# Conditioned transformer block with linear attention and a routed mixture of experts

A Trainium2 kernel in raw Bass, and a series of changes to it. Each change is traced through the code, then its result is given.

The kernel runs four batches of 512 tokens through a modulated norm, rotary linear attention, a residual and a second modulated norm, then routes each token to 8 of 64 experts beside one shared expert. Each engine runs its own instruction stream, with a batch loop whose parts are skewed against each other, and only counted semaphores order one engine against another. After routing, the feed-forward part walks 208 tiles of 128 rows in rounds of four: 16 shared tiles, loaded and stored by the sync engine, and then 192 expert tiles, which gpsimd gathers and scatter-adds. Buffers rotate by tile (`xg` and `ids` by four, `yb`, `iT`, `act` and `inter` by two), and eight PSUM banks are reused under semaphores such as `s_T`, `s_G`, `s_d` and `s_y`. In the end gpsimd adds the two accumulators `acc[0]` and `acc[1]`, and the sync engine writes the output.

## The inputs

The reference program's inputs, by name, type and shape:

~~~text
L0_attn_X: float32 [4, 512, 512]
L0_attn_W_in: float32 [1536, 512]
L0_attn_b_in: float32 [1536]
L0_attn_W_out: float32 [512, 512]
L0_attn_b_out: float32 [512]
L0_ffn_gate_w: float32 [64, 512]
L0_ffn_gu_w: float32 [64, 256, 512]
L0_ffn_dp_w: float32 [64, 512, 128]
L0_ffn_sh_gate_w: float32 [128, 512]
L0_ffn_sh_up_w: float32 [128, 512]
L0_ffn_sh_down_w: float32 [512, 128]
L0_ffn_sh_gate1_w: float32 [1, 512]
L0_c: float32 [4, 512]
L0_wmod: float32 [512, 3072]
~~~

## The kernel

This version passes the check below. Parts that the changes do not touch are left out, as marked.

~~~python
from contextlib import ExitStack
import numpy as np
import concourse.bass as bass
from concourse import mybir
ALU = mybir.AluOpType
ACT = mybir.ActivationFunctionType
F32 = mybir.dt.float32
BF16 = mybir.dt.bfloat16
I32 = mybir.dt.int32
U32 = mybir.dt.uint32
P = 128
BATCH = 4
SEQ = 512
D = 512
KC = D // P
TPB = SEQ // P
TOKENS = BATCH * SEQ
TILES = TOKENS // P
ROT = D // 2
HALF = ROT // 2
EXPERTS = 64
TOPK = 8
INNER = 128
EV = EXPERTS + 1
GU = 2 * INNER
WROW = KC * GU + D
WSLOTS = 4
SLOT_COLS = TOKENS // P
PAD_ID = TOKENS
ROWS = TOKENS + P
EXPERT_TILES = TOKENS * TOPK // P + EXPERTS
FLAT = TILES + EXPERT_TILES
ROUND = 4
SHARED_ROUNDS = TILES // ROUND
ROUNDS = FLAT // ROUND
DUMMY_COL = EV * SLOT_COLS
NMOD = 6
MODC = NMOD * KC
LN_EPS = 1e-5
NEG = -3.0e38
C_ID, C_TRI, C_TRI65, C_IOTA, C_FLAT = 0, 128, 256, 256 + EV, 256 + EV + EXPERTS
C_TOK = C_FLAT + FLAT
CONSTS = C_TOK + TILES
class Tally:
    def __init__(self, sem, start=0):
        self.sem, self.start, self.n = sem, start, 0
    def mark(self, ins):
        ins.then_inc(self.sem, 1)
        self.n += 1
        return self.start + self.n
def build(nc, x_in, w_in, b_col, b_row, w_out, bout_col, gates, experts, c_t, w_mod, tables, rope_rows,
          rope_cols, out):
    slots = nc.dram_tensor("slot_table", [P * EXPERTS * SLOT_COLS, 2], I32)
    h2_rows = nc.dram_tensor("h2_rows", [ROWS, D], F32)
    acc = [nc.dram_tensor(f"ffn_sum{i}", [ROWS, D], F32) for i in range(2)]
    mod_rows = nc.dram_tensor("mod_rows", [MODC * BATCH, P], F32)
    ctx = ExitStack()
    with ctx:
        def sb(name, shape, dt=F32):
            return ctx.enter_context(nc.sbuf_tensor(name, shape, dt))
        def sem(name):
            return ctx.enter_context(nc.semaphore(name))
# ... lines 63 to 164 left out
        bank = [ctx.enter_context(nc.psum_tensor(f"bank{i}", [P, 512], F32)) for i in range(8)]
# ... lines 166 to 262 left out
        def x_at(g):
            return x[:, bass.ds(g * D, D)]
        def mod_row(m, b):
            v = mod_view[m, bass.ds(b, 1), :, :].rearrange("o c f -> (o c) f")
            return v.unsqueeze(0).to_broadcast([P, KC, P])
        def apart(eng):
            eng.nop(nofuse=True)
        block = ctx.enter_context(nc.Block())
        @block.sync
        def _(sp):
# ... lines 273 to 291 left out
            sp.wait_ge(s_modw, 16)
            def load_rows_a(b):
                for m in range(3):
                    sp.dma_start(rows_a[:, m, :].rearrange("p (c f) -> p c f", c=KC), mod_row(m, b)).then_inc(s_rows_a, 16)
            def load_rows_b(b):
                for m in range(2):
                    sp.dma_start(rows_b[:, m, :].rearrange("p (c f) -> p c f", c=KC), mod_row(3 + m, b)).then_inc(s_rows_b, 16)
            load_rows_a(0)
            load_rows_b(0)
            for b in range(BATCH):
# ... lines 302 to 305 left out
            sp.dma_start(acc[0][TOKENS:ROWS, :], zrow[:, :]).then_inc(s_zero, 16)
            sp.dma_start(acc[1][:, :].rearrange("(g p) d -> p g d", p=P),
                         zrow[:, :].unsqueeze(1).to_broadcast([P, ROWS // P, D])).then_inc(s_zero, 16)
            sp.wait_ge(s_woa, KC)
            sp.wait_ge(s_res, TPB)
            load_rows_a(1)
            def round_sp(b, last):
                sp.wait_ge(s_h2, TPB * (b + 1))
                apart(sp)
                sp.dma_start(h2_view[bass.ds(b, 1)].rearrange("o p i d -> (o p) i d"), h2[:, :, :]).then_inc(s_h2w, 16)
                if not last:
                    load_rows_b(b + 1)
            with sp.Fori(0, BATCH - 2) as b:
                round_sp(b, False)
                sp.wait_ge(s_woa, KC * (b + 2))
                apart(sp)
                sp.wait_ge(s_res, TPB * (b + 2))
                apart(sp)
                load_rows_a(b + 2)
            round_sp(BATCH - 2, False)
            round_sp(BATCH - 1, True)
            def load_w(e):
                slot = wqkv[:, bass.ds((e & (WSLOTS - 1)) * WROW, WROW)] if not isinstance(e, int) else \
                    wqkv[:, (e % WSLOTS) * WROW:(e % WSLOTS + 1) * WROW]
                sp.dma_start(slot, ex_view[bass.ds(e, 1)].rearrange("o p w -> (o p) w")).then_inc(s_w, 16)
            sp.wait_ge(s_q, KC * BATCH)
            sp.wait_ge(s_kv, 2 * TPB * BATCH)
            for e in range(WSLOTS):
                if e:
                    sp.wait_ge(s_w, 16 * e)
                load_w(e)
            sp.wait_ge(s_h2w, 16 * BATCH)
            sp.wait_ge(s_zero, 48)
            def load_shared(t, s):
                if not (isinstance(t, int) and t < 4):
                    sp.wait_ge(s_T, t - 3)
                    apart(sp)
                sp.dma_start(xg[s], h2_tile[bass.ds(t, 1)].rearrange("o p d -> (o p) d")).then_inc(s_xs[s], 16)
            def store_shared(t, s):
                sp.wait_ge(s_y, t + 1)
                apart(sp)
                sp.dma_start(acc_tile[0][bass.ds(t, 1)].rearrange("o p d -> (o p) d"), yb[s % 2]).then_inc(s_ss[s % 2], 16)
            load_shared(0, 0)
            load_shared(1, 1)
            load_shared(2, 2)
            load_shared(3, 3)
            with sp.Fori(0, SHARED_ROUNDS - 1) as r:
                for s in range(ROUND):
                    store_shared(r * ROUND + s, s)
                    load_shared(r * ROUND + s + 4, s)
            for s in range(ROUND):
                store_shared(TILES - ROUND + s, s)
            sp.wait_ge(s_plan, 2)
            with sp.Fori(WSLOTS, EV) as e:
                done = sp.value_load(cum_i[0:1, bass.ds(e - WSLOTS, 1)], min_val=0, max_val=FLAT)
                sp.wait_ge(s_d, done)
                apart(sp)
                sp.wait_ge(s_w, 16 * e)
                apart(sp)
                load_w(e)
            def load_sums(b):
                if b >= 2:
                    sp.wait_ge(s_fo, TPB * (b - 1))
                sp.dma_start(fa[b % 2], acc_view[0][b]).then_inc(s_fl[b % 2], 16)
                sp.dma_start(fb[b % 2], acc_view[1][b]).then_inc(s_fl[b % 2], 16)
            sp.wait_ge(s_sc[0], 16 * (EXPERT_TILES // 2))
            sp.wait_ge(s_sc[1], 16 * (EXPERT_TILES // 2))
            load_sums(0)
            load_sums(1)
            for b in range(BATCH):
                sp.wait_ge(s_fo, TPB * (b + 1))
                sp.dma_start(out_view[b], x_tiles[:, b * TPB:(b + 1) * TPB, :]).then_inc(s_out, 16)
                if b + 2 < BATCH:
                    load_sums(b + 2)
            sp.wait_ge(s_out, 16 * BATCH)
        @block.gpsimd
        def _(pool):
            pool.memset(tbl[:, :, :], 0).then_inc(s_pres, 1)
            pool.memset(zrow[:, :], 0.0).then_inc(s_fill, 1)
# ... lines 385 to 387 left out
            PRES = 2 * TPB
            def residual(b):
                t = Tally(s_pres, PRES * b + 1)
                for i in range(TPB):
                    g = x_at(b * TPB + i)
                    pool.wait_ge(s_rows_a, 48 * (b + 1))
                    pool.wait_ge(s_xn, TPB * b + i + 1)
                    if i:
                        pool.wait_ge(s_res, TPB * b + i)
                    elif not (isinstance(b, int) and b == 0):
                        pool.wait_ge(s_res, TPB * b)
                    apart(pool)
                    a = t.mark(pool.tensor_tensor(pool_t, xn[:, i, :], rows_a[:, 1, :], ALU.mult))
                    c = t.mark(pool.tensor_tensor(g, g, rows_a[:, 2, :], ALU.add))
                    pool.wait_ge(s_pres, c)
                    apart(pool)
                    pool.tensor_tensor(g, g, pool_t, ALU.add).then_inc(s_res, 1)
            def finish_h2(b):
                for i in range(TPB):
                    pool.wait_ge(s_h2m, TPB * b + i + 1)
                    pool.tensor_tensor(h2[:, i, :], h2[:, i, :], rows_b[:, 1, :], ALU.add).then_inc(s_h2, 1)
            def scatter(b):
                for i in range(TPB):
                    pool.wait_ge(s_place, TPB * b + i + 1)
                    apart(pool)
                    for k in range(TOPK):
                        pool.indirect_dma_start(
                            out=slots[:, :], out_offset=bass.IndirectOffsetOnAxis(ap=place[:, i, k:k + 1], axis=0),
                            in_=pay[:, i, k, :], in_offset=None).then_inc(s_scat, 16)
            residual(0)
            pool.wait_ge(s_prefill, 16)
            with pool.Fori(0, BATCH - 1) as b:
                residual(b + 1)
                finish_h2(b)
                scatter(b)
            finish_h2(BATCH - 1)
            scatter(BATCH - 1)
            pool.wait_ge(s_scat, 16 * TOPK * TILES)
            pool.dma_start(tbl[:, SLOT_COLS:EV * SLOT_COLS, :], slots[:, :].rearrange("(p c) w -> p c w", p=P)).then_inc(s_tbl, 16)
            pool.wait_ge(s_tbl, 16)
            pool.wait_ge(s_plan, 2)
            def gather(t, r, s):
                col = pool.value_load(plan[0:1, 0, bass.ds(t, 1)], min_val=0, max_val=DUMMY_COL)
                if not (isinstance(t, int) and t < TILES + 4):
                    pool.wait_ge(s_sc[s % 2], 32 * (r - SHARED_ROUNDS) + 16 * (s // 2) - 16)
                pool.tensor_copy(ids[s][:, :], tbl[:, bass.ds(col, 1), :].rearrange("p o w -> p (o w)")).then_inc(s_ids, 1)
                pool.wait_ge(s_ids, t - TILES + 1)
                pool.wait_ge(s_T, t - 3)
                apart(pool)
                pool.indirect_dma_start(
                    out=xg[s], out_offset=None, in_=h2_rows[:, :],
                    in_offset=bass.IndirectOffsetOnAxis(ap=ids[s][:, 0:1], axis=0)).then_inc(s_xg[s], 16)
            def add_rows(t, r, s):
                pool.wait_ge(s_y, t + 1)
                pool.wait_ge(s_sc[s % 2], 32 * (r - SHARED_ROUNDS) + 16 * (s // 2))
                apart(pool)
                pool.indirect_dma_start(
                    out=acc[s % 2][:, :], out_offset=bass.IndirectOffsetOnAxis(ap=ids[s][:, 0:1], axis=0),
                    in_=yb[s % 2], in_offset=None, compute_op=ALU.add).then_inc(s_sc[s % 2], 16)
            gather(TILES, SHARED_ROUNDS, 0)
            gather(TILES + 1, SHARED_ROUNDS, 1)
            pool.wait_ge(s_ss[0], 16 * (TILES // 2))
            pool.wait_ge(s_ss[1], 16 * (TILES // 2))
            with pool.Fori(SHARED_ROUNDS, ROUNDS - 1) as r:
                for s in range(ROUND):
                    n = s + 2
                    gather(r * ROUND + n, r + n // ROUND, n % ROUND)
                    add_rows(r * ROUND + s, r, s)
            for s in range(ROUND):
                t = (ROUNDS - 1) * ROUND + s
                if t + 2 < FLAT:
                    gather(t + 2, ROUNDS - 1, s + 2)
                add_rows(t, ROUNDS - 1, s)
            for g in range(TILES):
                b, i = divmod(g, TPB)
                pool.wait_ge(s_fl[b % 2], 32 * (b // 2 + 1))
                pool.tensor_tensor(fa[b % 2][:, i, :], fa[b % 2][:, i, :], fb[b % 2][:, i, :], ALU.add).then_inc(s_fs, 1)
        @block.scalar
        def _(sc):
            sc.wait_ge(s_small, 48)
            sc.activation(silu_c[:, :], cT[:, :], ACT.Silu).then_inc(s_silu, 1)
            def take_root(b, n):
                sc.wait_ge(s_var[n], b + 1)
                sc.activation(root[:, n, :], var[:, n, :], ACT.Sqrt).then_inc(s_root[n], 1)
            def norm1(b):
                take_root(b, 0)
                sc.wait_ge(s_mv, b + 1)
                if not (isinstance(b, int) and b == 0):
                    sc.wait_ge(s_tpA, KC * b)
                    sc.wait_ge(s_res, TPB * b)
                for i in range(TPB):
                    sc.activation(xn[:, i, :], x_at(b * TPB + i), ACT.Identity, bias=shift[:, i:i + 1],
                                  scale=rstd[:, i:i + 1]).then_inc(s_xn, 1)
            def attend(b):
                sc.wait_ge(s_modv, 3)
                if not (isinstance(b, int) and b == 0):
                    sc.wait_ge(s_q, KC * b)
                    sc.wait_ge(s_kv, 2 * TPB * b)
                for c in range(KC):
                    sc.wait_ge(s_tpA, KC * b + c + 1)
                    sc.activation(hT[:, c, :], bank[c % 2][:, :], ACT.Identity,
                                  bias=modc[:, bass.ds(c * BATCH + b, 1)],
                                  scale=scale_a[:, bass.ds(c * BATCH + b, 1)]).then_inc(s_hT, 1)
                for i in range(TPB):
                    sc.wait_ge(s_kro, TPB * b + i + 1)
                    if i == 0 and not (isinstance(b, int) and b == 0):
                        sc.wait_ge(s_rn, b)
                    if i or not (isinstance(b, int) and b == 0):
                        sc.wait_ge(s_ksq, TPB * b + i)
                    sc.activation(square_junk, kb, ACT.Square, accum_out=ksq[:, i:i + 1]).then_inc(s_ksq, 1)
                take_root(b, 2)
                if not (isinstance(b, int) and b == 0):
                    sc.wait_ge(s_o, TPB * b)
                for c in range(KC):
                    sc.wait_ge(s_q, KC * b + c + 1)
                    sc.activation(qT[:, c, :], bank[4 + c % 2][:, :], ACT.Identity,
                                  bias=bqc[:, c:c + 1]).then_inc(s_qT, 1)
            def norm2(b):
                if not (isinstance(b, int) and b == 0):
                    sc.wait_ge(s_tpC, KC * b)
                    sc.wait_ge(s_h2w, 16 * b)
                take_root(b, 1)
                sc.wait_ge(s_mv2, b + 1)
                for i in range(TPB):
                    sc.activation(h2[:, i, :], x_at(b * TPB + i), ACT.Identity, bias=shift2[:, i:i + 1],
                                  scale=rstd2[:, i:i + 1]).then_inc(s_xn2, 1)
            def route(b):
                if not (isinstance(b, int) and b == 0):
                    sc.wait_ge(s_g, TPB * b)
                for c in range(KC):
                    sc.wait_ge(s_tpC, KC * b + c + 1)
                    sc.activation(h2T[:, c, :], bank[c % 2][:, :], ACT.Copy).then_inc(s_h2T, 1)
                if not (isinstance(b, int) and b == 0):
                    sc.wait_ge(s_place, TPB * b)
                for i in range(TPB):
                    sc.wait_ge(s_top, TPB * b + i + 1)
                    sc.activation(etop[:, i, :], topv[:, i, :], ACT.Exp, bias=ntop[:, i:i + 1],
                                  accum_out=esum[:, i:i + 1]).then_inc(s_ex, 1)
                    sc.activation(esh[:, i:i + 1], logit[:, i, 0:1], ACT.Exp, scale=-1.0).then_inc(s_ex, 1)
            norm1(0)
            attend(0)
            with sc.Fori(0, BATCH - 1) as b:
                norm1(b + 1)
                norm2(b)
                attend(b + 1)
                route(b)
            norm2(BATCH - 1)
            route(BATCH - 1)
            def take_x(t, s):
                sc.wait_ge(s_T, t + 1)
                if not (isinstance(t, int) and t < 2):
                    sc.wait_ge(s_G, t - 1)
                sc.activation(h2T[:, 2 + s % 2, :], bank[s % 2][:, :], ACT.Copy).then_inc(s_xT, 1)
            def silu(t, s):
                sc.wait_ge(s_G, t + 1)
                if not (isinstance(t, int) and t < 2):
                    sc.wait_ge(s_in, t - 1)
                sc.activation(act[s % 2][:, :], bank[2 + s % 2][:, 0:INNER], ACT.Silu).then_inc(s_sl, 1)
            def round_act(r, last=False):
                for s in range(ROUND):
                    if not (last and s == ROUND - 1):
                        take_x(r * ROUND + s + 1, s + 1)
                    silu(r * ROUND + s, s)
            take_x(0, 0)
            round_act(0)
            with sc.Fori(1, ROUNDS - 1) as r:
                round_act(r)
            round_act(ROUNDS - 1, last=True)
        @block.vector
        def _(ve):
            def step(t, ins):
                ve.wait_ge(t.sem, t.mark(ins))
# ... lines 560 to 566 left out
            def one_over_root(t, n, to):
                step(t, ve.reciprocal(to, root[:, n, :]))
                step(t, ve.tensor_tensor(corr[:, n, :], to, to, ALU.mult))
                step(t, ve.tensor_tensor(corr[:, n, :], corr[:, n, :], var[:, n, :], ALU.mult))
                step(t, ve.tensor_scalar(corr[:, n, :], corr[:, n, :], -0.5, 1.5, ALU.mult, ALU.add))
            def stats1(b):
                t = Tally(s_vl, (2 * TPB + 5) * b)
                if not (isinstance(b, int) and b == 0):
                    ve.wait_ge(s_xn, TPB * b)
                    ve.wait_ge(s_mv, b)
                for i in range(TPB):
                    a = t.mark(ve.bn_stats(stats[:, i, :], x_at(b * TPB + i)))
                for i in range(TPB):
                    ve.wait_ge(s_vl, a - TPB + 1 + i)
                    apart(ve)
                    c = t.mark(ve.bn_aggr(mean_var[:, i, :], stats[:, i, :]))
                ve.wait_ge(s_vl, c)
                ve.tensor_scalar(var[:, 0, :], mean_var[:, :, 1], LN_EPS, None, ALU.add).then_inc(s_var[0], 1)
                ve.wait_ge(s_root[0], b + 1)
                one_over_root(t, 0, rstd[:, :])
                step(t, ve.tensor_tensor(rstd[:, :], rstd[:, :], corr[:, 0, :], ALU.mult))
                ve.scalar_tensor_tensor(out=shift[:, :], in0=mean_var[:, :, 0], scalar=-1.0, in1=rstd[:, :],
                                        op0=ALU.mult, op1=ALU.mult).then_inc(s_mv, 1)
# ... lines 590 to 613 left out
            VA = TPB * 6 + 4 + 5
            def attend(b):
                t = Tally(s_va, VA * b)
                for i in range(TPB):
                    ve.wait_ge(s_kv, 2 * TPB * b + 2 * i + 1)
                    if i or not (isinstance(b, int) and b == 0):
                        ve.wait_ge(s_ksq, TPB * b + i)
                        ve.wait_ge(s_kvp, TPB * b + i)
                    t.mark(ve.tensor_tensor(kb, bank[2][:, :], bias_kv[:, 0, :], ALU.add))
                    ve.wait_ge(s_va, t.start + t.n)
                    ve.nop().then_inc(s_kvr, 1)
                    t.mark(ve.tensor_tensor(rope_t[:, 0:HALF], kb[:, HALF:ROT], ksin[:, i, 0:HALF], ALU.mult))
                    c = t.mark(ve.tensor_tensor(rope_t[:, HALF:ROT], kb[:, 0:HALF], ksin[:, i, HALF:ROT], ALU.mult))
                    ve.wait_ge(s_va, c)
                    step(t, ve.tensor_tensor(kb[:, 0:ROT], kb[:, 0:ROT], kcos[:, i, :], ALU.mult))
                    step(t, ve.tensor_tensor(kb[:, 0:ROT], kb[:, 0:ROT], rope_t[:, 0:ROT], ALU.add))
                    ve.nop().then_inc(s_kro, 1)
                    ve.wait_ge(s_kv, 2 * TPB * b + 2 * i + 2)
                    step(t, ve.tensor_tensor(vb, bank[3][:, :], bias_kv[:, 1, :], ALU.add))
                    ve.nop().then_inc(s_kvr, 1)
                    if i == 0 and not (isinstance(b, int) and b == 0):
                        ve.wait_ge(s_as, b)
                    ve.tensor_tensor(kv[:, i, :], kb, vb, ALU.mult).then_inc(s_kvp, 1)
                ve.wait_ge(s_ksq, TPB * (b + 1))
                ve.tensor_scalar(var[:, 2, :], ksq[:, :], 1e-24, None, ALU.max).then_inc(s_var[2], 1)
                ve.wait_ge(s_root[2], b + 1)
                if not (isinstance(b, int) and b == 0):
                    ve.wait_ge(s_rn, b)
                    ve.wait_ge(s_as, b)
                one_over_root(t, 2, krn[:, :])
                ve.tensor_tensor(krn[:, :], krn[:, :], corr[:, 2, :], ALU.mult).then_inc(s_rn, 1)
                ve.wait_ge(s_qT, KC * b + 2)
                if not (isinstance(b, int) and b == 0):
                    ve.wait_ge(s_qro, 2 * b)
                t.mark(ve.tensor_tensor(rope_q[0], qT[:, 1, :], qsin[:, :], ALU.mult))
                c = t.mark(ve.tensor_tensor(rope_q[1], qT[:, 0, :], qsin[:, :], ALU.mult))
                ve.wait_ge(s_va, c)
                t.mark(ve.tensor_tensor(qT[:, 0, :], qT[:, 0, :], qcos[:, :], ALU.mult))
                c = t.mark(ve.tensor_tensor(qT[:, 1, :], qT[:, 1, :], qcos[:, :], ALU.mult))
                ve.wait_ge(s_va, c)
                ve.tensor_tensor(qT[:, 0, :], qT[:, 0, :], rope_q[0], ALU.subtract).then_inc(s_qro, 1)
                ve.tensor_tensor(qT[:, 1, :], qT[:, 1, :], rope_q[1], ALU.add).then_inc(s_qro, 1)
                ve.wait_ge(s_as, b + 1)
                ve.wait_ge(s_rows_a, 48 * (b + 1))
                if not (isinstance(b, int) and b == 0):
                    ve.wait_ge(s_woa, KC * b)
                step(t, ve.tensor_copy(asum[:, :], bank[6][:, 0:KC]))
                if not (isinstance(b, int) and b == 0):
                    ve.wait_ge(s_o, TPB * b)
                for k in range(KC):
                    ve.scalar_tensor_tensor(out=woa[:, k, :], in0=wo[:, k, :], scalar=asum[:, k:k + 1],
                                            in1=rows_a[:, 0, :], op0=ALU.mult, op1=ALU.mult).then_inc(s_woa, 1)
                assert t.n == VA, t.n
            VB = 3 * TPB + 5
            def finish(b):
                t = Tally(s_vb, VB * b)
                if not (isinstance(b, int) and b == 0):
                    ve.wait_ge(s_mv2, b)
                    ve.wait_ge(s_xn2, TPB * b)
                for i in range(TPB):
                    g = x_at(b * TPB + i)
                    ve.wait_ge(s_o, TPB * b + i + 1)
                    ve.wait_ge(s_res, TPB * b + i + 1)
                    step(t, ve.tensor_tensor(g, bank[4 + i % 2][:, :], g, ALU.add))
                    ve.nop().then_inc(s_or, 1)
                    step(t, ve.bn_stats(stats2[:, i, :], g))
                    apart(ve)
                    step(t, ve.bn_aggr(mean_var2[:, i, :], stats2[:, i, :]))
                ve.tensor_scalar(var[:, 1, :], mean_var2[:, :, 1], LN_EPS, None, ALU.add).then_inc(s_var[1], 1)
                ve.wait_ge(s_root[1], b + 1)
                one_over_root(t, 1, rstd2[:, :])
                step(t, ve.tensor_tensor(rstd2[:, :], rstd2[:, :], corr[:, 1, :], ALU.mult))
                ve.scalar_tensor_tensor(out=shift2[:, :], in0=mean_var2[:, :, 0], scalar=-1.0,
                                        in1=rstd2[:, :], op0=ALU.mult, op1=ALU.mult).then_inc(s_mv2, 1)
                for i in range(TPB):
                    ve.wait_ge(s_rows_b, 32 * (b + 1))
                    ve.wait_ge(s_xn2, TPB * b + i + 1)
                    ve.tensor_tensor(h2[:, i, :], h2[:, i, :], rows_b[:, 0, :], ALU.mult).then_inc(s_h2m, 1)
                assert t.n == VB
            VC = 7 * TPB + 17 * TPB + 2
            def route(b):
                t = Tally(s_vc, (VC + 1) * b)
                ve.wait_ge(s_rk, TPB * b)
                step(t, ve.tensor_copy(seen[:, 0, :], seen[:, TPB, :]))
                ve.wait_ge(s_scat, 16 * TOPK * TPB * b)
                ve.wait_ge(s_g, TPB * (b + 1))
                c = t.mark(ve.tensor_copy(logit[:, :, :].rearrange("p i e -> p (i e)"), bank[7][:, 0:TPB * EV]))
                ve.wait_ge(s_vc, c)
                for i in range(TPB):
                    apart(ve)
                    step(t, ve.max(topv[:, i, :], logit[:, i, 1:EV]))
                    ve.tensor_scalar(ntop[:, i:i + 1], topv[:, i, 0:1], -1.0, None, ALU.mult).then_inc(s_top, 1)
                    t.mark(ve.max_index(topi[:, i, :], topv[:, i, :], logit[:, i, 1:EV]))
                    step(t, ve.match_replace(replaced[:, i, :], topv[:, i, :], logit[:, i, 1:EV], NEG))
                    step(t, ve.tensor_tensor(mask[:, i, 1:EV], replaced[:, i, :], logit[:, i, 1:EV], ALU.not_equal))
                    step(t, ve.tensor_tensor(seen[:, i + 1, :], seen[:, i, :], mask[:, i, :], ALU.add))
                    ve.nop().then_inc(s_mask, 1)
                    t.mark(ve.tensor_copy(topif[:, i, :], topi[:, i, :]))
                    step(t, ve.tensor_copy(idx_i[:, i, :], topi[:, i, :]))
                ve.wait_ge(s_rk, TPB * (b + 1))
                step(t, ve.tensor_copy(rank_all[:, :, :].rearrange("p i e -> p (i e)"), bank[6][:, 8:8 + TPB * EV]))
                for i in range(TPB):
                    g = b * TPB + i
                    for k in range(TOPK):
                        c = t.mark(ve.scalar_tensor_tensor(
                            out=pick[:, k, :], in0=const[:, C_IOTA:C_IOTA + EXPERTS], scalar=topif[:, i, k:k + 1],
                            in1=rank_all[:, i, 1:EV], op0=ALU.is_equal, op1=ALU.mult,
                            accum_out=rank_f[:, i, k:k + 1]))
                    ve.wait_ge(s_vc, c)
                    step(t, ve.tensor_copy(rank_i[:, i, :], rank_f[:, i, :]))
                    t.mark(ve.tensor_scalar(place_r[:, i, :], rank_i[:, i, :], P - 1, 10, ALU.bitwise_and, ALU.logical_shift_left))
                    t.mark(ve.tensor_scalar(place_q[:, i, :], rank_i[:, i, :], 7, None, ALU.logical_shift_right))
                    step(t, ve.tensor_scalar(place_e[:, i, :], idx_i[:, i, :], 4, None, ALU.logical_shift_left))
                    step(t, ve.tensor_tensor(place_q[:, i, :], place_q[:, i, :], place_e[:, i, :], ALU.bitwise_or))
                    t.mark(ve.tensor_tensor(place[:, i, :], place_q[:, i, :], place_r[:, i, :], ALU.bitwise_or))
                    ve.wait_ge(s_ex, 2 * TPB * b + 2 * i + 2)
                    t.mark(ve.tensor_scalar(sh1[:, i:i + 1], esh[:, i:i + 1], 1.0, None, ALU.add))
                    step(t, ve.reciprocal(rsum[:, i:i + 1], esum[:, i:i + 1]))
                    t.mark(ve.tensor_scalar(pay[:, i, :, 0], zero8[:, :], const[:, bass.ds(C_TOK + g, 1)], None, ALU.add))
                    ve.tensor_scalar(pay[:, i, :, 1].bitcast(F32), etop[:, i, :], rsum[:, i:i + 1], None, ALU.mult).then_inc(s_gr, 1)
                    ve.wait_ge(s_gr, TPB * b + i + 1)
                    ve.reciprocal(gate_sh[:, bass.ds(g, 1)], sh1[:, i:i + 1]).then_inc(s_place, 1)
                assert t.n == VC + 1, t.n
            ve.wait_ge(s_att, 16 * 7)
            ve.wait_ge(s_fill, 3)
            attend(0)
            ve.wait_ge(s_xrest, 16 * (BATCH - 1))
            with ve.Fori(0, BATCH - 1) as b:
                stats1(b + 1)
                finish(b)
                attend(b + 1)
                route(b)
            finish(BATCH - 1)
            route(BATCH - 1)
            ve.wait_ge(s_cnt, 1)
            step(t0, ve.tensor_copy(count_i[:, :], bank[6][0:EV, 0:1]))
            step(t0, ve.tensor_scalar(count_f[:, :], count_i[:, :], float(P - 1), None, ALU.add))
            step(t0, ve.tensor_copy(count_i[:, :], count_f[:, :]))
            step(t0, ve.tensor_scalar(tiles_i[:, :], count_i[:, :], 7, None, ALU.logical_shift_right))
            step(t0, ve.tensor_copy(tiles_f[:, :], tiles_i[:, :]))
# ... lines 754 to 758 left out
            t0.mark(ve.tensor_copy(cum_i[:, :], bank[6][0:1, 8:8 + EV]))
            ve.tensor_scalar(past[:, :], const[0:EV, C_FLAT:C_FLAT + FLAT], cum[:, 0:1], None, ALU.is_ge).then_inc(s_past, 1)
            ve.wait_ge(s_flat, 1)
            t0.mark(ve.tensor_tensor(plan_f[:, 0, :], bank[7][0:1, 0:FLAT], const[0:1, C_FLAT:C_FLAT + FLAT], ALU.add))
            step(t0, ve.tensor_scalar(plan_f[:, 1, :], bank[7][0:1, 256:256 + FLAT], float(EV - 1), None, ALU.min))
            step(t0, ve.tensor_scalar(plan_f[:, 0, :], plan_f[:, 0, :], float(DUMMY_COL), None, ALU.min))
            t0.mark(ve.tensor_copy(plan[:, 0, :], plan_f[:, 0, :]))
# ... lines 766 to 779 left out
            def take_y(t, r, s, shared):
                ve.wait_ge(s_d, t + 1)
                if shared or (isinstance(t, int) and t < TILES + 2):
                    if not (isinstance(t, int) and t < 2):
                        ve.wait_ge(s_ss[s % 2], 32 * r + 16 * (s // 2))
                else:
                    ve.wait_ge(s_sc[s % 2], 32 * (r - SHARED_ROUNDS) + 16 * (s // 2))
                ve.tensor_copy(yb[s % 2], bank[4 + s % 2][:, :]).then_inc(s_y, 1)
            def take_inter(t, s):
                ve.wait_ge(s_I, t + 1)
                if not (isinstance(t, int) and t < 2):
                    ve.wait_ge(s_d, t - 1)
                ve.tensor_copy(iT[s % 2][:, :], bank[6 + s % 2][:, 0:P]).then_inc(s_iT, 1)
            def round_ve(r, shared, first=False):
                for s in range(ROUND):
                    t = r * ROUND + s
# ... lines 796 to 802 left out
            with ve.Fori(1, SHARED_ROUNDS) as r:
                round_ve(r, True)
            ve.wait_ge(s_tbl, 16)
            round_ve(SHARED_ROUNDS, False)
            with ve.Fori(SHARED_ROUNDS + 1, ROUNDS) as r:
                round_ve(r, False)
            take_y(FLAT - 1, ROUNDS - 1, ROUND - 1, False)
            for g in range(TILES):
                b, i = divmod(g, TPB)
                ve.wait_ge(s_fs, g + 1)
# ... lines 813 to 817 left out
        def _(pe):
# ... lines 819 to 822 left out
                    mm = pe.matmul(bank[0][:, n * BATCH:(n + 1) * BATCH], wmod[:, k, n * P:(n + 1) * P],
                                   silu_c[:, k * BATCH:(k + 1) * BATCH], start=(k == 0), stop=(k == KC - 1))
            mm.then_inc(s_mod, 1)
            pe.wait_ge(s_modv, 3)
            pe.wait_ge(s_const, 16)
            pe.transpose(bank[1][0:MODC * BATCH, 0:P], modf[:, :], ident).then_inc(s_modT, 1)
            pe.wait_ge(s_modr, 1)
            pe.wait_ge(s_win, 16)
            def attend(b):
                for c in range(KC):
                    if c == 0 and not (isinstance(b, int) and b == 0):
                        pe.wait_ge(s_hT, KC * b)
                        pe.wait_ge(s_h2T, KC * (b - 1))
                    if c >= 2:
                        pe.wait_ge(s_hT, KC * b + c - 1)
                    for i in range(TPB):
                        if c == 0:
                            pe.wait_ge(s_xn, TPB * b + i + 1)
                        mm = pe.transpose(bank[c % 2][:, i * P:(i + 1) * P], xn[:, i, c * P:(c + 1) * P], ident)
                    mm.then_inc(s_tpA, 1)
                pe.wait_ge(s_hT, KC * (b + 1))
                for i in range(TPB):
                    for j in range(2):
                        if i or not (isinstance(b, int) and b == 0):
                            pe.wait_ge(s_kvr, 2 * TPB * b + 2 * (i - 1) + j + 1)
                        for k in range(KC):
                            mm = pe.matmul(bank[2 + j][:, :], hT[:, k, i * P:(i + 1) * P],
                                           win[:, k, (j + 1) * D:(j + 2) * D], start=(k == 0), stop=(k == KC - 1))
                        mm.then_inc(s_kv, 1)
                def queries(c):
                    if c < 2 and not (isinstance(b, int) and b == 0):
                        pe.wait_ge(s_or, TPB * b)
                    if c >= 2:
                        pe.wait_ge(s_qT, KC * b + c - 1)
                    for k in range(KC):
                        mm = pe.matmul(bank[4 + c % 2][:, :], win[:, k, c * P:(c + 1) * P], hT[:, k, :],
                                       start=(k == 0), stop=(k == KC - 1))
                    mm.then_inc(s_q, 1)
                queries(0)
                queries(1)
                pe.wait_ge(s_rn, b + 1)
                pe.wait_ge(s_kvp, TPB * (b + 1))
                if not (isinstance(b, int) and b == 0):
                    pe.wait_ge(s_woa, KC * b)
                if not (isinstance(b, int) and b <= 1):
                    pe.wait_ge(s_place, TPB * (b - 1))
                for c in range(KC):
                    for i in range(TPB):
                        mm = pe.matmul(bank[6][:, c:c + 1], kv[:, i, c * P:(c + 1) * P], krn[:, i:i + 1],
                                       start=(i == 0), stop=(i == TPB - 1))
                mm.then_inc(s_as, 1)
                queries(2)
                queries(3)
            def project(b):
                pe.wait_ge(s_qT, KC * (b + 1))
                pe.wait_ge(s_qro, 2 * (b + 1))
                pe.wait_ge(s_woa, KC * (b + 1))
                for i in range(TPB):
                    if i >= 2:
                        pe.wait_ge(s_or, TPB * b + i - 1)
                    for k in range(KC):
                        mm = pe.matmul(bank[4 + i % 2][:, :], qT[:, k, i * P:(i + 1) * P], woa[:, k, :],
                                       start=(k == 0), stop=(k == KC - 1))
                    mm.then_inc(s_o, 1)
            def route(b, hT_done):
                pe.wait_ge(s_h2, TPB * (b + 1))
                pe.wait_ge(s_hT, hT_done)
                if not (isinstance(b, int) and b == 0):
                    pe.wait_ge(s_top, TPB * b)
                    pe.wait_ge(s_place, TPB * b)
                for c in range(KC):
                    if c >= 2:
                        pe.wait_ge(s_h2T, KC * b + c - 1)
                    for i in range(TPB):
                        mm = pe.transpose(bank[c % 2][:, i * P:(i + 1) * P], h2[:, i, c * P:(c + 1) * P], ident)
                    mm.then_inc(s_tpC, 1)
                pe.wait_ge(s_h2T, KC * (b + 1))
                for i in range(TPB):
                    for k in range(KC):
                        mm = pe.matmul(bank[7][:, i * EV:(i + 1) * EV], h2T[:, k, i * P:(i + 1) * P], gate_w[:, k, :],
                                       start=(k == 0), stop=(k == KC - 1))
                    mm.then_inc(s_g, 1)
                for i in range(TPB):
                    pe.wait_ge(s_mask, TPB * b + i + 1)
                    o = bank[6][:, 8 + i * EV:8 + (i + 1) * EV]
                    pe.matmul(o, tri_bf[:, :], mask[:, i, :], start=True, stop=False)
                    pe.matmul(o, ones_bf[:, :], seen[:, i, :], start=False, stop=True).then_inc(s_rk, 1)
            pe.wait_ge(s_cst, 5)
            attend(0)
            pe.wait_ge(s_att, 16 * 7)
            with pe.Fori(0, BATCH - 1) as b:
                project(b)
                attend(b + 1)
                route(b, KC * (b + 2))
            project(BATCH - 1)
            route(BATCH - 1, KC * BATCH)
            pe.wait_ge(s_place, TILES)
            pe.matmul(bank[6][0:EV, 0:1], seen[:, TPB, :], ones_bf[:, 0:1], start=True, stop=True).then_inc(s_cnt, 1)
            pe.wait_ge(s_ntile, 1)
            pe.matmul(bank[6][0:EV, 1:2], const[0:EV, C_TRI65:C_TRI65 + EV], tiles_f[:, :], start=True, stop=True)
            pe.matmul(bank[6][0:1, 8:8 + EV], tiles_f[:, :], const[0:EV, C_TRI65:C_TRI65 + EV],
                      start=True, stop=True).then_inc(s_cum, 1)
            pe.wait_ge(s_past, 1)
            pe.matmul(bank[7][0:1, 0:FLAT], col_step[:, :], past[:, :], start=True, stop=True)
            pe.matmul(bank[7][0:1, 256:256 + FLAT], ones1[0:EV, :], past[:, :], start=True, stop=True).then_inc(s_flat, 1)
            def turn(t, r, s, shared):
                if shared:
                    pe.wait_ge(s_xs[s], 16 * (r + 1))
                else:
                    pe.wait_ge(s_xg[s], 16 * (r - SHARED_ROUNDS + 1))
                if not (isinstance(t, int) and t < 2):
                    pe.wait_ge(s_xT, t - 1)
                for k in range(KC):
                    mm = pe.transpose(bank[s % 2][:, k * P:(k + 1) * P], xg[s][:, k * P:(k + 1) * P], ident)
                mm.then_inc(s_T, 1)
            def gate_up(t, s, w):
                pe.wait_ge(s_xT, t + 1)
                if not (isinstance(t, int) and t < 2):
                    pe.wait_ge(s_in, t - 1)
                for k in range(KC):
                    mm = pe.matmul(bank[2 + s % 2][:, 0:GU], xT[s % 2][:, k, :], wqkv[:, bass.ds(w + k * GU, GU)],
                                   start=(k == 0), stop=(k == KC - 1))
                mm.then_inc(s_G, 1)
            def down(t, s, w):
                pe.wait_ge(s_iT, t + 1)
                if not (isinstance(t, int) and t < 2):
                    pe.wait_ge(s_y, t - 1)
                pe.matmul(bank[4 + s % 2][:, :], iT[s % 2][:, :], wqkv[:, bass.ds(w + KC * GU, D)],
                          start=True, stop=True).then_inc(s_d, 1)
            def turn_inter(t, s):
                pe.wait_ge(s_in, t + 1)
                if not (isinstance(t, int) and t < 2):
                    pe.wait_ge(s_iT, t - 1)
                pe.transpose(bank[6 + s % 2][:, 0:P], inter[s % 2][:, :], ident).then_inc(s_I, 1)
            def round_pe(r, shared, first=False, last=False):
                before = 0
                if not shared:
# ... lines 960 to 1026 left out
def kernel(**inputs):
# ... lines 1028 to 1031 left out
    for name, a in _layout(inputs).items():
        arrays[f"in_{name}"] = a
        args.append(nc.dram_tensor(f"in_{name}", a.shape, mybir.dt.from_np(a.dtype), kind="ExternalInput").ap())
    out = nc.dram_tensor("out_dram", (TOKENS, D), F32, kind="ExternalOutput").ap()
# ... lines 1036 to 1039 left out
~~~

## The check

Each version is built for the chip and then run in the instruction-level simulator with its race detector on. The run must end, and the outputs must be finite and agree with the reference within bounds. A version can fail by a data race (a PSUM bank conflict among them), a semaphore race, a deadlock, NaN or inf, wrong values, a read of memory that it has not written, or a refusal by the build. The simulator fills memory that was never written with NaN and refuses most reads of bytes that still belong to an earlier tile.

## Change 1, to the kernel above

~~~diff
--- before.py
+++ after.py
@@ -344,7 +344,7 @@
             def store_shared(t, s):
                 sp.wait_ge(s_y, t + 1)
                 apart(sp)
-                sp.dma_start(acc_tile[0][bass.ds(t, 1)].rearrange("o p d -> (o p) d"), yb[s % 2]).then_inc(s_ss[s % 2], 16)
+                sp.dma_start(acc_tile[0][bass.ds(t, 1)].rearrange("o p d -> (o p) d"), yb[s % 2]).then_inc(s_sc[s % 2], 16)
             load_shared(0, 0)
             load_shared(1, 1)
             load_shared(2, 2)
@@ -368,8 +368,8 @@
                     sp.wait_ge(s_fo, TPB * (b - 1))
                 sp.dma_start(fa[b % 2], acc_view[0][b]).then_inc(s_fl[b % 2], 16)
                 sp.dma_start(fb[b % 2], acc_view[1][b]).then_inc(s_fl[b % 2], 16)
-            sp.wait_ge(s_sc[0], 16 * (EXPERT_TILES // 2))
-            sp.wait_ge(s_sc[1], 16 * (EXPERT_TILES // 2))
+            sp.wait_ge(s_sc[0], 16 * (FLAT // 2))
+            sp.wait_ge(s_sc[1], 16 * (FLAT // 2))
             load_sums(0)
             load_sums(1)
             for b in range(BATCH):
~~~

The change makes `store_shared` signal `s_sc` instead of `s_ss` and raises the two final `sp` waits on `s_sc` to count all `FLAT` tiles. Two things are to be checked: whether every remaining wait on `s_ss`, in `take_y` and before the gpsimd rounds, can still be met, and whether the `s_sc` thresholds in `gather`, `add_rows` and `take_y` match the semaphore's new count.

All 16 shared stores go through the line in `store_shared` that carried `.then_inc(s_ss[s % 2], 16)`. They now post to `s_sc`, so `s_ss[0]` and `s_ss[1]` stay at 0. In `take_y`, shared tiles 0 and 1 skip the wait, but tile 2 (r = 0, s = 2) needs `s_ss[0]` at 32 * 0 + 16 * 1 = 16. Vector parks there with `s_y` at 2.

Sync then stops in `store_shared` for tile 2, which needs `s_y` at 3. The load of tile 6 is issued behind that store, so `s_T` cannot pass 6, and gpsimd's `gather` of tile 16 needs `s_T` at 13. Every engine now depends on vector, and vector's count cannot move. The two gpsimd waits for `s_ss` at 128 are equally unreachable.

`s_sc` would hold 128 per parity from eight stores before any scatter-add. The final 16 * 104 counts these, but `add_rows` still asks only 16 at tile 18, so its threshold no longer stands for tile 16's scatter-add. That second fault lies in the expert rounds, behind the parked shared ones.

Verdict: it deadlocks.

Result: the version deadlocked.

~~~text
DeadlockException: Deadlock detected!
simulate(): machine quiescent with 6 timeline(s) still parked — deadlock:
  The program has branches, so an instruction said to be still to come may never run.
  Core 0: DVE is stuck at I-2591 (TensorCopy, kernel.py:787): s_ss0 (Sem191) is 0 and must be >= 16. Nothing found on this core adds to it.
  Core 0: SP is stuck at I-218 (EventSemaphore, just before kernel.py:347): s_y (Sem190) is 2 and must be >= 3. DVE I-2591 (TensorCopy, kernel.py:787) would add 1, but DVE is stuck at it; 13 more instructions would add to it.
  Core 0: ACT is stuck at I-1324 (EventSemaphore, just before kernel.py:540): s_T (Sem182) is 6 and must be >= 7. PE I-3459 (Matmult, kernel.py:936) adds 1 on each pass of its loop, and PE is stuck in that loop at I-3472; 14 more instructions would add to it.
[cut]
~~~

## Change 2, to the kernel above

~~~diff
--- before.py
+++ after.py
@@ -448,16 +448,16 @@
             gather(TILES + 1, SHARED_ROUNDS, 1)
             pool.wait_ge(s_ss[0], 16 * (TILES // 2))
             pool.wait_ge(s_ss[1], 16 * (TILES // 2))
-            with pool.Fori(SHARED_ROUNDS, ROUNDS - 1) as r:
+            def round_pool(r, last=False):
                 for s in range(ROUND):
                     n = s + 2
-                    gather(r * ROUND + n, r + n // ROUND, n % ROUND)
+                    if not (last and n >= ROUND):
+                        gather(r * ROUND + n, r + n // ROUND, n % ROUND)
                     add_rows(r * ROUND + s, r, s)
-            for s in range(ROUND):
-                t = (ROUNDS - 1) * ROUND + s
-                if t + 2 < FLAT:
-                    gather(t + 2, ROUNDS - 1, s + 2)
-                add_rows(t, ROUNDS - 1, s)
+            round_pool(SHARED_ROUNDS)
+            with pool.Fori(SHARED_ROUNDS + 1, ROUNDS - 1) as r:
+                round_pool(r)
+            round_pool(ROUNDS - 1, last=True)
             for g in range(TILES):
                 b, i = divmod(g, TPB)
                 pool.wait_ge(s_fl[b % 2], 32 * (b // 2 + 1))
@@ -526,7 +526,11 @@
                     sc.activation(esh[:, i:i + 1], logit[:, i, 0:1], ACT.Exp, scale=-1.0).then_inc(s_ex, 1)
             norm1(0)
             attend(0)
-            with sc.Fori(0, BATCH - 1) as b:
+            norm1(1)
+            norm2(0)
+            attend(1)
+            route(0)
+            with sc.Fori(1, BATCH - 1) as b:
                 norm1(b + 1)
                 norm2(b)
                 attend(b + 1)
@@ -693,9 +697,11 @@
             VC = 7 * TPB + 17 * TPB + 2
             def route(b):
                 t = Tally(s_vc, (VC + 1) * b)
-                ve.wait_ge(s_rk, TPB * b)
+                if not (isinstance(b, int) and b == 0):
+                    ve.wait_ge(s_rk, TPB * b)
                 step(t, ve.tensor_copy(seen[:, 0, :], seen[:, TPB, :]))
-                ve.wait_ge(s_scat, 16 * TOPK * TPB * b)
+                if not (isinstance(b, int) and b == 0):
+                    ve.wait_ge(s_scat, 16 * TOPK * TPB * b)
                 ve.wait_ge(s_g, TPB * (b + 1))
                 c = t.mark(ve.tensor_copy(logit[:, :, :].rearrange("p i e -> p (i e)"), bank[7][:, 0:TPB * EV]))
                 ve.wait_ge(s_vc, c)
@@ -832,7 +838,8 @@
                 for c in range(KC):
                     if c == 0 and not (isinstance(b, int) and b == 0):
                         pe.wait_ge(s_hT, KC * b)
-                        pe.wait_ge(s_h2T, KC * (b - 1))
+                        if not (isinstance(b, int) and b == 1):
+                            pe.wait_ge(s_h2T, KC * (b - 1))
                     if c >= 2:
                         pe.wait_ge(s_hT, KC * b + c - 1)
                     for i in range(TPB):
@@ -910,7 +917,10 @@
             pe.wait_ge(s_cst, 5)
             attend(0)
             pe.wait_ge(s_att, 16 * 7)
-            with pe.Fori(0, BATCH - 1) as b:
+            project(0)
+            attend(1)
+            route(0, KC * 2)
+            with pe.Fori(1, BATCH - 1) as b:
                 project(b)
                 attend(b + 1)
                 route(b, KC * (b + 2))
~~~

The change moves the first iteration of the gpsimd expert, scalar and tensor batch loops out as static code, and guards several waits by static batch index. Two things are to be checked: whether `round_pool` issues each `gather` and `add_rows` once, in order and with the needed `s_sc` thresholds, and whether each wait skipped on `s_h2T`, `s_rk` or `s_scat` has nothing earlier to order.

Tiles 16 and 17 are gathered before the rounds. `round_pool(SHARED_ROUNDS)` gathers 18 to 21 and adds 16 to 19, the loop covers r = 5 to 50, and the last call drops n = 4 and 5, so it gathers 206 and 207 and adds 204 to 207. Each of the 192 expert tiles is gathered once and added once, in order. With static r = 4, `gather` skips its wait for tiles 18 and 19, whose threshold is 16 - 16 = 0. Tile 20 asks `s_sc[0]` for 16, which the earlier-issued add of tile 16 posts, so `ids[0]` is not overwritten early.

On tensor, `attend(1)` skips `s_h2T` >= 4 * 0. Its first `route` is issued after that, and `pe.wait_ge(s_hT, KC * b)` still asks 4 before banks 0 and 1 are reused. Vector calls `route` with a loop register or with 3, so the guards on `s_rk` and `s_scat` never skip anything. Scalar's static `norm2(0)` and `route(0)` skip only thresholds that are multiples of b = 0.

Verdict: it passes the check.

Result: the version passed the check.

## Change 3, on top of change 2

~~~diff
--- before.py
+++ after.py
@@ -315,15 +315,12 @@
                 sp.dma_start(h2_view[bass.ds(b, 1)].rearrange("o p i d -> (o p) i d"), h2[:, :, :]).then_inc(s_h2w, 16)
                 if not last:
                     load_rows_b(b + 1)
-            with sp.Fori(0, BATCH - 2) as b:
-                round_sp(b, False)
-                sp.wait_ge(s_woa, KC * (b + 2))
-                apart(sp)
-                sp.wait_ge(s_res, TPB * (b + 2))
-                apart(sp)
-                load_rows_a(b + 2)
-            round_sp(BATCH - 2, False)
-            round_sp(BATCH - 1, True)
+            for b in range(BATCH):
+                round_sp(b, b == BATCH - 1)
+                if b + 2 < BATCH:
+                    sp.wait_ge(s_woa, KC * (b + 2))
+                    sp.wait_ge(s_res, TPB * (b + 2))
+                    load_rows_a(b + 2)
             def load_w(e):
                 slot = wqkv[:, bass.ds((e & (WSLOTS - 1)) * WROW, WROW)] if not isinstance(e, int) else \
                     wqkv[:, (e % WSLOTS) * WROW:(e % WSLOTS + 1) * WROW]
@@ -416,7 +413,10 @@
                             in_=pay[:, i, k, :], in_offset=None).then_inc(s_scat, 16)
             residual(0)
             pool.wait_ge(s_prefill, 16)
-            with pool.Fori(0, BATCH - 1) as b:
+            residual(1)
+            finish_h2(0)
+            scatter(0)
+            with pool.Fori(1, BATCH - 1) as b:
                 residual(b + 1)
                 finish_h2(b)
                 scatter(b)
@@ -439,7 +439,8 @@
                     in_offset=bass.IndirectOffsetOnAxis(ap=ids[s][:, 0:1], axis=0)).then_inc(s_xg[s], 16)
             def add_rows(t, r, s):
                 pool.wait_ge(s_y, t + 1)
-                pool.wait_ge(s_sc[s % 2], 32 * (r - SHARED_ROUNDS) + 16 * (s // 2))
+                if not (isinstance(t, int) and t < TILES + 2):
+                    pool.wait_ge(s_sc[s % 2], 32 * (r - SHARED_ROUNDS) + 16 * (s // 2))
                 apart(pool)
                 pool.indirect_dma_start(
                     out=acc[s % 2][:, :], out_offset=bass.IndirectOffsetOnAxis(ap=ids[s][:, 0:1], axis=0),
@@ -744,7 +745,11 @@
             ve.wait_ge(s_fill, 3)
             attend(0)
             ve.wait_ge(s_xrest, 16 * (BATCH - 1))
-            with ve.Fori(0, BATCH - 1) as b:
+            stats1(1)
+            finish(0)
+            attend(1)
+            route(0)
+            with ve.Fori(1, BATCH - 1) as b:
                 stats1(b + 1)
                 finish(b)
                 attend(b + 1)
~~~

The change unrolls the sync batch loop, peels the first iteration of the gpsimd and vector batch loops, and skips the `s_sc` wait in `add_rows` for the first two expert tiles. Two things are to be checked: whether those two `add_rows` calls need no earlier scatter-add to have landed, and whether the static `route(0)` on vector is ordered without its `s_rk` and `s_scat` waits.

In `add_rows` the wait is skipped only for static t = 16 and 17, both in `round_pool(SHARED_ROUNDS)`. There r - SHARED_ROUNDS is 0 and `s // 2` is 0, so each skipped wait asked for 0. Tile 16 is the first scatter-add into `acc[0]` and tile 17 the first into `acc[1]`. The earlier writes of these tensors stay ordered: gpsimd waits for both `s_ss` at 16 * 8 = 128, and sync passed `sp.wait_ge(s_zero, 48)` before any shared store. Tile 18 still waits for 16.

Static `route(0)` on vector skips `s_rk` >= 0 and `s_scat` >= 0. For later batches these hold back writes of `seen`, `place` and `pay` until the previous batch's matmuls and scatters have read them. At batch 0 tensor's matmuls wait for `s_mask` and gpsimd's scatters for `s_place`, both posted inside this same `route`.

The peeled calls keep the loop body's order on both engines. The sync loop loads `rows_a` for batches 2 and 3 behind `s_woa` and `s_res` at 8 and 12, and the two `apart` calls it loses are `nop`s.

Verdict: it passes the check.

Result: the version passed the check.

## Change 4, to the kernel above

~~~diff
--- before.py
+++ after.py
@@ -428,8 +428,7 @@
             pool.wait_ge(s_plan, 2)
             def gather(t, r, s):
                 col = pool.value_load(plan[0:1, 0, bass.ds(t, 1)], min_val=0, max_val=DUMMY_COL)
-                if not (isinstance(t, int) and t < TILES + 4):
-                    pool.wait_ge(s_sc[s % 2], 32 * (r - SHARED_ROUNDS) + 16 * (s // 2) - 16)
+                pool.wait_ge(s_sc[s % 2], 32 * r + 16 * (s // 2) - 16)
                 pool.tensor_copy(ids[s][:, :], tbl[:, bass.ds(col, 1), :].rearrange("p o w -> p (o w)")).then_inc(s_ids, 1)
                 pool.wait_ge(s_ids, t - TILES + 1)
                 pool.wait_ge(s_T, t - 3)
@@ -439,7 +438,7 @@
                     in_offset=bass.IndirectOffsetOnAxis(ap=ids[s][:, 0:1], axis=0)).then_inc(s_xg[s], 16)
             def add_rows(t, r, s):
                 pool.wait_ge(s_y, t + 1)
-                pool.wait_ge(s_sc[s % 2], 32 * (r - SHARED_ROUNDS) + 16 * (s // 2))
+                pool.wait_ge(s_sc[s % 2], 32 * r + 16 * (s // 2))
                 apart(pool)
                 pool.indirect_dma_start(
                     out=acc[s % 2][:, :], out_offset=bass.IndirectOffsetOnAxis(ap=ids[s][:, 0:1], axis=0),
~~~

The change computes the `s_sc` thresholds in `gather` and `add_rows` from `r` itself rather than `r - SHARED_ROUNDS`, and removes the guard on the wait in `gather`. Two things are to be checked: whether the increments issued before each wait let `s_sc` reach its threshold, and whether these thresholds agree with what `take_y` and the final `sp` waits assume `s_sc` counts.

Gpsimd's first expert call is `gather(TILES, SHARED_ROUNDS, 0)`, with r = 4 and s = 0. Without the guard it waits for `s_sc[0]` at 32 * 4 + 0 - 16 = 112. `s_sc` receives 16 from each `add_rows`, while shared stores post to `s_ss`, so the count is 0. Reaching 112 takes seven scatter-adds into `acc[0]`, and all of them come later in gpsimd's own program. The engine waits for instructions behind its wait.

The rest stops in turn. The transfer of tile 16 into `xg[0]` is never issued, so tensor's `turn` for tile 16 cannot see `s_xg[0]` at 16 and `s_T` stays at 16. Scalar calls `take_x` for tile 16 before `silu` for tile 15, so it parks at `s_T` >= 17 and `s_sl` stays at 15.

The other users count expert tiles alone: `take_y` subtracts SHARED_ROUNDS, and sync ends at 16 * 96. The new thresholds are 128 too high for that count. The first `add_rows` would ask 128, an equal fault, but gpsimd meets the `gather` first.

Verdict: it deadlocks.

Result: the version deadlocked.

~~~text
DeadlockException: Deadlock detected!
simulate(): machine quiescent with 5 timeline(s) still parked — deadlock:
  Core 0: PL waits for an instruction of its own.
  The program has branches, so an instruction said to be still to come may never run.
  Core 0: PL is stuck at I-4295 (FusedRegOps, just before kernel.py:432): s_sc0 (Sem193) is 0 and must be >= 112. PL I-797 (DMACopy, kernel.py:443) would add 16, but comes 31 instructions after this wait, on the same engine; 3 more instructions would add to it.
  Core 0: DVE is stuck at I-2660 (EventSemaphore, just before kernel.py:777): s_sl (Sem185) is 15 and must be >= 16. ACT I-1320 (Activation, kernel.py:544) adds 1 on each pass of its loop, and ACT is stuck in that loop at I-1340; 7 more instructions would add to it.
[cut]
~~~

## Change 5, on top of change 3

~~~diff
--- before.py
+++ after.py
@@ -413,10 +413,7 @@
                             in_=pay[:, i, k, :], in_offset=None).then_inc(s_scat, 16)
             residual(0)
             pool.wait_ge(s_prefill, 16)
-            residual(1)
-            finish_h2(0)
-            scatter(0)
-            with pool.Fori(1, BATCH - 1) as b:
+            with pool.Fori(0, BATCH - 1) as b:
                 residual(b + 1)
                 finish_h2(b)
                 scatter(b)
@@ -439,8 +436,7 @@
                     in_offset=bass.IndirectOffsetOnAxis(ap=ids[s][:, 0:1], axis=0)).then_inc(s_xg[s], 16)
             def add_rows(t, r, s):
                 pool.wait_ge(s_y, t + 1)
-                if not (isinstance(t, int) and t < TILES + 2):
-                    pool.wait_ge(s_sc[s % 2], 32 * (r - SHARED_ROUNDS) + 16 * (s // 2))
+                pool.wait_ge(s_sc[s % 2], 32 * (r - SHARED_ROUNDS) + 16 * (s // 2))
                 apart(pool)
                 pool.indirect_dma_start(
                     out=acc[s % 2][:, :], out_offset=bass.IndirectOffsetOnAxis(ap=ids[s][:, 0:1], axis=0),
@@ -922,10 +918,7 @@
             pe.wait_ge(s_cst, 5)
             attend(0)
             pe.wait_ge(s_att, 16 * 7)
-            project(0)
-            attend(1)
-            route(0, KC * 2)
-            with pe.Fori(1, BATCH - 1) as b:
+            with pe.Fori(0, BATCH - 1) as b:
                 project(b)
                 attend(b + 1)
                 route(b, KC * (b + 2))
~~~

The change puts the first batch iteration on gpsimd and tensor back into their runtime loops and makes the `s_sc` wait in `add_rows` unconditional, leaving scalar and vector peeled. Two things are to be checked: whether the restored loops' waits, such as those on `s_h2T` and `s_place`, can be met at `b = 0`, and whether the first `add_rows` waits ask `s_sc` for a reachable count.

In the restored tensor loop, trip 0 calls `attend(b + 1)` with a register, so the static guards do not skip and the waits are issued: `s_h2T` at 4 * 0 and `s_place` at 4 * 0. Then `route` asks `s_top` and `s_place` for 0 and `s_hT` for 4 * 2 = 8, which scalar's static `attend(1)` completes before its own `route(0)`. In trip 1, `attend(2)` needs `s_place` at 4. Vector posts that in `route(0)`, ahead of its `attend(2)`, and the `s_g` and `s_rk` it needs there come from tensor's trip 0. On gpsimd, trip 0 asks `s_rows_a` for 96, loaded by sync's `load_rows_a(1)`, then `s_h2m` and `s_place` from 1 to 4, posted by vector's `finish(0)` and `route(0)`.

`round_pool(SHARED_ROUNDS)` has r = 4, so `add_rows` for tiles 16 and 17 asks `s_sc` for 0, its starting count. Tiles 18 and 19 ask for 16, which tiles 16 and 17 post from earlier in the same stream. In general the threshold is 16 times the same-parity adds already issued, so each is reachable.

Verdict: it passes the check.

Result: the version passed the check.
